# A change to a kernel

A Trainium2 kernel in raw Bass. Each change is traced through the code before it is run; then its result is given, and at the end why.

## The inputs

From the reference program:

~~~python
kernel_name = 'mk_gnn_resnorm_d4_gnn_r16_9bc49c'
~~~

The reference program's inputs, by name, type and shape:

~~~text
x: float32 [3125, 128]
src: int32 [50000]
dst: int32 [50000]
edge_attr_128: float32 [50000, 128]
edge_weight: float32 [50000]
L0_gnn_W1: float32 [128, 128]
L0_gnn_b1: float32 [128]
L0_gnn_W2: float32 [128, 128]
L0_gnn_b2: float32 [128]
L0_gnn_W3: float32 [128, 128]
L0_gnn_b3: float32 [128]
L1_gnn_weight_l: float32 [128, 128]
L1_gnn_weight_r: float32 [128, 128]
L1_gnn_att: float32 [1, 4, 32]
L1_gnn_bias: float32 [128]
L2_gnn_W_f: float32 [384, 128]
L2_gnn_b_f: float32 [128]
L2_gnn_W_s: float32 [384, 128]
L2_gnn_b_s: float32 [128]
L3_gnn_conv_W: float32 [10, 128, 128]
L3_gnn_conv_b: float32 [10, 128]
L3_gnn_ln_g: float32 [10, 128]
L3_gnn_ln_b: float32 [10, 128]
L3_gnn_res_W: float32 [128, 128]
L3_gnn_res_b: float32 [128]
L3_gnn_res_g: float32 [128]
L3_gnn_res_beta: float32 [128]
~~~

## The kernel

This version passes the check below. Parts that the changes do not touch are left out, as marked.

~~~python
import numpy as np
import concourse.bass as bass
from concourse import mybir
F32 = mybir.dt.float32
I32 = mybir.dt.int32
BF16 = mybir.dt.bfloat16
ALU = mybir.AluOpType
ACT = mybir.ActivationFunctionType
AX = mybir.AxisListType
N = 3125
E = 50000
D = 128
T = 125
NS = N // T
G = 25
NG = N // G
Q = 4
EB = 128 * Q
UM = -(-E // EB) + NG
UM += -UM % 4
PARTS = 3
UT = UM + 8
ER = T
EC = E // ER
BIG = 1.0e6
def wait_alone(eng, c, sem, value):
    eng.wait_ge(sem, value)
    eng.sem_inc(c["ticks"], 1)
class Order:
    def __init__(self, eng, sem):
        self.eng, self.sem, self.n, self.base = eng, sem, 0, 0
    def link(self, ins):
        ins.then_inc(self.sem, 1)
        self.n += 1
        self.eng.wait_ge(self.sem, self.base + self.n)
class Semaphores:
    def __init__(self, nc):
        self.nc, self.taken, self.c, self.stages = nc, [], {}, 0
    def take(self, name):
        self.taken.append(self.nc.alloc_semaphore(name))
        return self.taken[-1]
    def begin(self, c):
# ... lines 43 to 45 left out
    def end(self):
        self.nc.clear_and_free_semaphores(self.taken)
        self.nc.all_engine_barrier()
        self.taken = []
        self.begin(self.c)
# ... lines 51 to 57 stand in the diff
        "gat": nc.dram_tensor("gat_out", [N, D], F32).ap(),
        "p_dst": nc.dram_tensor("gate_target_rows", [PARTS, N, 2 * D], BF16).ap(),
        "p_src": nc.dram_tensor("gate_source_rows", [N, 2 * D], F32).ap(),
    }
def constants(nc, c):
    s_c = c["sems"].take("constants_step")
    with nc.Block() as block:
        @block.gpsimd
        def _(pool):
# ... lines 67 to 72 left out
            o.link(nc.gpsimd.tensor_copy(c["ramp"][:, :], c["ramp_i"][:, :]))
            o.link(nc.gpsimd.tensor_copy(c["lane"][:, :], c["lane_i"][:, :]))
            o.link(nc.gpsimd.affine_select(out=c["ident"][:, :], in_=c["ident"][:, :], compare_op=ALU.not_equal,
                                           fill=1.0, base=0, pattern=[[-1, 128]], channel_multiplier=1))
def prepare(nc, c, d, x_src, x_dst, x_w):
    s_ld = c["sems"].take("edge_inputs_loaded")
    s_st = c["sems"].take("edge_list_stored")
    s_v = c["sems"].take("prepare_vector_step")
    s_p = c["sems"].take("prepare_pool_step")
    s_il = c["sems"].take("edge_list_interleaved")
    s_row = c["sems"].take("search_rows_gathered")
    s_ask = c["sems"].take("search_rows_known")
    s_in = c["sems"].take("prepare_matmul_operand")
    s_mm = c["sems"].take("prepare_matmul_done")
    s_tab = c["sems"].take("block_tables_ready")
    s_blk = [c["sems"].take(f"edge_blocks_loaded_{k}") for k in range(2)]
    def sb(name, shape, dt=F32):
        return ctx.enter_context(nc.sbuf_tensor(name, shape, dt))
    from contextlib import ExitStack
    with ExitStack() as ctx:
# ... lines 93 to 97 left out
        below = sb("rows_below", [ER, NG + 1])
# ... lines 99 to 107 left out
        before = sb("earlier_groups", [NG, NG])
# ... lines 109 to 112 left out
        base = sb("group_first_block", [NG, 1])
# ... lines 114 to 122 left out
        ps = ctx.enter_context(nc.psum_tensor("prep_psum", [128, 2, 512], F32))
# ... lines 124 to 127 left out
        block = ctx.enter_context(nc.Block())
# ... lines 129 to 138 left out
        def _(sp):
            sp.dma_start(ei[:, 0, :], x_src.rearrange("(p c) -> p c", p=ER)).then_inc(s_ld, 16)
            sp.dma_start(ei[:, 1, :], x_dst.rearrange("(p c) -> p c", p=ER)).then_inc(s_ld, 16)
            sp.dma_start(ei[:, 2, :], x_w.bitcast(I32).rearrange("(p c) -> p c", p=ER)).then_inc(s_ld, 16)
            sp.wait_ge(s_il, 1)
            sp.dma_start(d["edges"][0:E, :].rearrange("(p c) w -> p (c w)", p=ER), el[:, :, :].rearrange("p c w -> p (c w)")).then_inc(s_st, 16)
            sp.dma_start(d["edges"][E:E + EB, :].rearrange("(p c) w -> p (c w)", p=128), pad[:, :, :].rearrange("p c w -> p (c w)")).then_inc(s_st, 16)
            load_blocks(sp, 0)
        @block.scalar
        def _(act):
            load_blocks(act, 1)
# ... lines 150 to 164 left out
            o.link(nc.gpsimd.tensor_scalar(thrp[:, :], c["lane"][0:NG + 1, :], float(G), 0.0, ALU.mult, ALU.add))
# ... lines 166 to 193 left out
        def _(dve):
# ... lines 195 to 220 left out
            o.link(vec.tensor_scalar(hits[0:1, 0:UM], c["ramp"][0:1, 0:UM], prs[:, 0:1], 0.0, ALU.is_lt, ALU.add, accum_out=prs[:, 1:2]))
            o.link(vec.tensor_copy(c["pairs_i"][:, :], prs[:, 1:2]))
            o.link(vec.tensor_scalar(prs[:, 0:1], ps[0:1, 1, 0:1], 0.25, -0.5, ALU.mult, ALU.add))
            o.link(vec.tensor_scalar(hits[0:1, 0:UM], c["ramp"][0:1, 0:UM], prs[:, 0:1], 0.0, ALU.is_lt, ALU.add, accum_out=prs[:, 1:2]))
# ... lines 225 to 228 left out
            vec.tensor_scalar(begun[:, :], c["ramp"][0:NG, 0:UT], base[:, 0:1], None, ALU.is_ge).then_inc(s_in, 1)
# ... lines 230 to 236 left out
            o.link(vec.tensor_copy(c["group_i"][:, :], gof[0:1, :]))
            vec.tensor_copy(e0i[:, :], e0f[0:1, :]).then_inc(s_tab, 1)
            vec.memset(c["goes_on"][:, 0:1], 0.0)
            o.link(vec.tensor_tensor(c["goes_on"][:, 1:UT], gof[:, 1:UT], gof[:, 0:UT - 1], ALU.is_equal))
# ... lines 241 to 246 left out
            vec.tensor_copy(c["e_w"][:, :].bitcast(I32), meta[:, :, 2])
# ... lines 248 to 261 left out
            o.link(vec.tensor_tensor(dl[:, :].rearrange("p (u q) -> p u q", q=Q), dl[:, :].rearrange("p (u q) -> p u q", q=Q),
                                     gof[:, :].unsqueeze(2).to_broadcast([128, UT, Q]), ALU.subtract))
            o.link(vec.tensor_scalar(tmp[:, :], dl[:, :], 0.0, None, ALU.is_ge))
            o.link(vec.scalar_tensor_tensor(tmp[:, :], dl[:, :], float(G), tmp[:, :], ALU.is_lt, ALU.mult))
            qq = c["e_cell"]
# ... lines 267 to 363 stand in the diff
        def sb(name, shape, dt=F32):
            return ctx.enter_context(nc.sbuf_tensor(name, shape, dt))
        sums = sb("degree_parts", [NG, NS * G])
        deg = sb("degree", [NG, G])
# ... lines 368 to 370 left out
        s_ld = c["sems"].take("degree_parts_loaded")
        s_v = c["sems"].take("degree_vector_step")
        s_a = c["sems"].take("degree_root_ready")
        s_o = c["sems"].take("dinv_ready")
        s_st = c["sems"].take("dinv_stored")
        s_bk = c["sems"].take("dinv_loaded")
        s_in = c["sems"].take("degree_guarded_ready")
# ... lines 378 to 384 stand in the diff
            with nc.allow_non_contiguous_dma(reason="3125 values, once"):
                sp.dma_start(c["dinv_n"][:, :], d["dinv"].rearrange("(s r) -> r s", r=T)).then_inc(s_bk, 16)
            sp.dma_start(c["dinv_b"][:, :], d["dinv"].unsqueeze(0).to_broadcast([128, N])).then_inc(s_bk, 16)
            sp.wait_ge(s_bk, 32)
        @block.scalar
        def _(act):
            act.wait_ge(s_in, 1)
            nc.scalar.activation(y[:, :], safe[:, :], ACT.Sqrt).then_inc(s_a, 1)
        @block.vector
# ... lines 394 to 400 stand in the diff
            dve.wait_ge(s_a, 1)
            o.link(vec.reciprocal(y[:, :], y[:, :]))
            o.link(vec.tensor_tensor(z[:, :], y[:, :], y[:, :], ALU.mult))
            o.link(vec.tensor_tensor(z[:, :], z[:, :], safe[:, :], ALU.mult))
            o.link(vec.tensor_scalar(z[:, :], z[:, :], -0.5, 1.5, ALU.mult, ALU.add))
            o.link(vec.tensor_tensor(y[:, :], y[:, :], z[:, :], ALU.mult))
            vec.scalar_tensor_tensor(y[:, :], deg[:, :], 0.0, y[:, :], ALU.is_gt, ALU.mult).then_inc(s_o, 1)
def shared_tensors(nc):
    def sb(name, shape, dt=F32):
        return nc.alloc_sbuf_tensor(name, shape, dt)
    return {
        "sems": Semaphores(nc),
        "ramp_i": sb("ramp_i", [128, 640], I32), "ramp": sb("ramp", [128, 640]),
        "lane_i": sb("lane_i", [128, 1], I32), "lane": sb("lane", [128, 1]),
        "ones": sb("ones", [128, 128]), "ident": sb("ident", [128, 128]), "mean_w": sb("mean_w", [128, 128]),
        "pairs_i": sb("block_pairs", [1, 1], I32), "quads_i": sb("block_quads", [1, 1], I32), "group_i": sb("block_group_i", [1, UT], I32),
        "goes_on": sb("block_goes_on", [128, UT]), "self_at": sb("block_self_at", [128, UT]),
        "first_i": sb("block_first_edge", [1, UT], I32),
# ... lines 419 to 424 stand in the diff
BLK = 20
NB = NG // BLK
# ... lines 427 to 430 left out
HEADS, HF = 4, 32
SLOPE = 0.2
LOG_EXP = "natural_log_exp_and_others"
def scope(nc, stack):
    def sb(name, shape, dt=F32):
        return stack.enter_context(nc.sbuf_tensor(name, shape, dt))
# ... lines 437 to 442 stand in the diff
        sb, pb = scope(nc, ctx)
        xn = sb(tag + "_nodes", [T, NS, D])
        bt = sb(tag + "_bias", [128, 1])
        pt = pb(tag + "_transposed", [128, 2, 4, 128])
        s_ld, s_t, s_c = (c["sems"].take(f"{tag}_{n}") for n in ("loaded", "tiles_transposed", "tiles_copied"))
        block = ctx.enter_context(nc.Block())
        @block.sync
        def _(sp):
            sp.dma_start(xn[:, :, :], x.rearrange("(s r) f -> r s f", r=T)).then_inc(s_ld, 16)
            if bias is not None:
                with nc.allow_non_contiguous_dma(reason="one value to a partition"):
                    sp.dma_start(bt[:, :], bias.unsqueeze(1)).then_inc(s_ld, 16)
            if then is not None:
                then(sp)
        @block.tensor
        def _(pe):
            pe.wait_ge(s_ld, 16 if bias is None else 32)
            for s in range(NS):
                if s % 4 == 0 and s >= 8:
                    pe.wait_ge(s_c, s // 4 - 1)
                t = nc.tensor.transpose(pt[:, s // 4 % 2, s % 4, 0:T], xn[:, s, :], c["ident"][0:T, 0:T])
                if s % 4 == 3 or s == NS - 1:
                    t.then_inc(s_t, 1)
# ... lines 466 to 475 left out
PER = 18
SPANS = [(g, min(PER, NG - g)) for g in range(0, NG, PER)]
NSP = len(SPANS)
# ... lines 479 to 481 left out
class Layers:
    def __init__(self, nc, c, ctx, tag, weights, vectors, norm):
        sb, _ = scope(nc, ctx)
        self.tag, self.norm, self.weights, self.vectors = tag, norm, weights, vectors
        self.L = L = len(weights)
# ... lines 487 to 499 stand in the diff
        for r, v in enumerate(self.vectors):
            for l in range(len(v)):
                sp.dma_start(self.rows[r * self.L + l:r * self.L + l + 1, :], v[l].unsqueeze(0)).then_inc(self.s_w, 16)
        self.load(sp, d, 0)
        self.load(sp, d, 1)
def gcn_layers(nc, c, d, ly):
    from contextlib import ExitStack
    L, tag, norm, w, ring, nv = ly.L, ly.tag, ly.norm, ly.w, ly.ring, ly.nv
    with ExitStack() as ctx:
        sb, pb = scope(nc, ctx)
# ... lines 510 to 525 left out
            c["sems"].take(f"{tag}_{n}") for n in names)
        blocks = [(l, b, SPANS[b][0] * G, SPANS[b][1] * G) for l in range(L) for b in range(NSP)]
        block = ctx.enter_context(nc.Block())
        @block.sync
        def _(sp):
            for n in range(2, len(blocks)):
                sp.wait_ge(s_bs, n - 1)
                ly.load(sp, d, n)
        @block.tensor
        def _(pe):
# ... lines 536 to 551 left out
            def variance(n):
                cols = blocks[n][3]
                pe.wait_ge(s_sq, n + 1)
                nc.tensor.matmul(mp[:, 1, 0:cols], c["mean_w"][:, :], sq[:, 0:cols], start=True, stop=True).then_inc(s_vr, 1)
            multiply(0, 0)
            multiply(0, 1)
            for n, (l, b, _, cols) in enumerate(blocks):
                pe.wait_ge(ly.s_a[n % 2], (n // 2 + 1) * 16)
                if n >= 2:
                    pe.wait_ge(s_br, n - 1)
                for s in range(NS):
                    if b == 0:
                        for k in range(NSP):
                            if s == READY[k][0]:
# ... lines 566 to 572 stand in the diff
                    if n >= 1 and s == MUL_AT and blocks[n - 1][0] + 1 < L:
                        multiply(blocks[n - 1][0] + 1, blocks[n - 1][1])
                m.then_inc(s_bs, 1)
# ... lines 576 to 578 left out
        def _(act):
            act.wait_ge(s_vec, 1)
            act.wait_ge(s_e, 1)
            for n, (l, b, c0, cols) in enumerate(blocks):
                row = [vecs[:, r * L + l:r * L + l + 1] for r in range(nv)]
                yk = y[:, n % 2, 0:cols]
                if not norm:
                    act.wait_ge(s_br, n + 1)
                    nc.scalar.activation(c["h_t"][:, c0:c0 + cols], yk, ACT.Relu, bias=row[0]).then_inc(s_out, 1)
# ... lines 588 to 590 left out
                nc.scalar.activation(sq[:, 0:cols], yk, ACT.Square, bias=row[0]).then_inc(s_sq, 1)
# ... lines 592 to 640 left out
        sb, pb = scope(nc, ctx)
# ... lines 642 to 645 left out
        s_v, s_v2, s_sum, s_mn, s_ct, s_sq, s_vr, s_dv, s_out, s_e = (c["sems"].take(f"{tag}_{n}") for n in (
            "vec_step", "act_step", "sum_ready", "mean_ready", "centred", "squares_ready", "variance_ready", "deviation_ready", "out", "eps_ready"))
        block = ctx.enter_context(nc.Block())
        @block.sync
        def _(sp):
            if meanwhile is not None:
                meanwhile(sp)
# ... lines 653 to 712 left out
        sb, pb = scope(nc, ctx)
# ... lines 714 to 718 left out
        split = sb(tag + "_parts", [T, PARTS, NS, width], BF16)
# ... lines 720 to 725 left out
        s_w, s_v, s_n, s_b, s_mm, s_o, s_st, s_pt, s_rest = (c["sems"].take(f"{tag}_{n}") for n in (
            "loaded", "vec_step", "weights_ready", "bias_cleared", "tile_multiplied", "rows_ready", "rows_stored", "part_ready", "rest_ready"))
        NRUN = -(-NS // per)
        loads = sum(len(ws) + len(bs) for ws, bs, _ in tables)
        block = ctx.enter_context(nc.Block())
# ... lines 731 to 746 left out
        def _(act):
            for p in range(PARTS):
                for k, ch in enumerate(chunks):
                    if p == 0:
                        act.wait_ge(s_o, min(NRUN, -(-ch.stop // per)))
                    else:
                        act.wait_ge(s_rest, (p - 1) * len(chunks) + k + 1)
                    nc.scalar.copy(split[:, p, ch, :], out[:, 0, ch, :]).then_inc(s_pt, 1)
# ... lines 755 to 777 left out
        def _(pe):
            pe.wait_ge(s_n, 1)
            for m, (t, s0, n) in enumerate(runs):
                if m >= 2:
                    pe.wait_ge(s_o, m - 1)
                for s in range(n):
                    i = nc.tensor.matmul(ps[:, m % 2, s, :], c["x_t"][:, (s0 + s) * T:(s0 + s + 1) * T], w[:, t, :], start=True, stop=True)
                i.then_inc(s_mm, 1)
# ... lines 786 to 810 left out
def attention(nc, c, d, att):
    from contextlib import ExitStack
    with ExitStack() as ctx:
        sb, pb = scope(nc, ctx)
        NH = HEADS * G
        QH = Q * HEADS
        HW = HF + 1
# ... lines 818 to 840 left out
        run = sb("running_max", [G, 2, HEADS])
        part = sb("running_sums", [G, 2, HEADS, HW])
# ... lines 843 to 853 left out
        p_a = pb("block_sum_psum", [128, 512])
# ... lines 855 to 859 left out
         s_msg, s_A, s_rm, s_ch, s_ex, s_t2, s_run, s_sg, s_si, s_O) = (c["sems"].take("att_" + n) for n in names)
        s_g = [c["sems"].take(f"att_sources_gathered_{k}") for k in range(4)]
        s_hl = [c["sems"].take(f"att_group_rows_loaded_{k}") for k in range(4)]
        s_st = [c["sems"].take(f"att_group_out_stored_{k}") for k in range(2)]
        block = ctx.enter_context(nc.Block())
# ... lines 865 to 983 left out
            vec.tensor_scalar(begins[:, :], c["goes_on"][:, :], -NEG, NEG, ALU.mult, ALU.add).then_inc(s_bg, 1)
            dve.wait_ge(s_bg, 1)
            def onehots(i, b):
                vec.tensor_tensor(oh[:, b % 4, :, :], c["ramp"][:, 0:G].unsqueeze(1).to_broadcast([128, Q, G]),
                                  c["e_dst"][:, bass.ds((i * 4 + b) * Q, Q)].unsqueeze(2).to_broadcast([128, Q, G]), ALU.is_equal).then_inc(s_oh, 1)
# ... lines 989 to 1046 left out
        sb, pb = scope(nc, ctx)
# ... lines 1048 to 1063 left out
        cur = sb("gate_group_sum", [128, 2, G])
# ... lines 1065 to 1067 left out
        p_a = pb("gate_sum_psum", [128, 512])
        names = ("weights_loaded", "weights_negated", "pool_step", "index_copied", "onehot_raw", "onehot", "onehot_t", "onehot_t_copied",
                 "edge_t", "edge_t_copied", "core_sum", "core_sum_read", "core_abs", "core_exp", "log", "softplus", "gate", "messages", "block_sum", "group_sum")
        (s_w, s_wn, s_p, s_ix, s_or, s_oh, s_T, s_oht, s_eT, s_et, s_z, s_zr, s_ab, s_ex, s_ln, s_sp, s_gt, s_msg, s_A, s_O) = (
            c["sems"].take("gate_" + n) for n in names)
        s_g = [c["sems"].take(f"gate_sources_gathered_{k}") for k in range(4)]
        s_hl = [c["sems"].take(f"gate_group_rows_loaded_{k}") for k in range(4)]
        s_e = [c["sems"].take(f"gate_edges_loaded_{k}") for k in range(4)]
        s_st = [c["sems"].take(f"gate_group_sum_stored_{k}") for k in range(2)]
        block = ctx.enter_context(nc.Block())
        @block.gpsimd
        def _(pool):
            nc.gpsimd.tensor_copy(ident_b[:, :], c["ident"][:, :]).then_inc(s_p, 1)
            gather_blocks(pool, nc, c, d["p_src"], idx, xj, s_ix, s_g, s_zr)
# ... lines 1082 to 1178 left out
            def onehots(i, b):
                vec.tensor_tensor(oh[:, b % 4, :, :], c["ramp"][:, 0:G].unsqueeze(1).to_broadcast([128, Q, G]),
                                  c["e_dst"][:, bass.ds((i * 4 + b) * Q, Q)].unsqueeze(2).to_broadcast([128, Q, G]), ALU.is_equal).then_inc(s_or, 1)
                dve.wait_ge(s_or, done(i, b))
                vec.tensor_copy(ohb[:, b % 4, :, :].rearrange("p q (a n) -> p q a n", a=PARTS),
                                oh[:, b % 4, :, :].unsqueeze(2).to_broadcast([128, Q, PARTS, G])).then_inc(s_oh, 1)
# ... lines 1185 to 1208 left out
                    vec.scalar_tensor_tensor(cur[:, j % 2, :], cur[:, 1 - j % 2, :], c["goes_on"][:, bass.ds(i * 4 + b - 1, 1)], p_a[:, 0:G],
                                             ALU.mult, ALU.add).then_inc(s_O, 1)
# ... lines 1211 to 1214 left out
        sb, pb = scope(nc, ctx)
# ... lines 1216 to 1222 left out
        s_ld, s_y, s_b, s_mn, s_ct, s_sq, s_vr, s_dv, s_v, s_nm, s_e, s_o = (c["sems"].take("res_" + n) for n in (
            "loaded", "multiplied", "biased", "mean_ready", "centred", "squares_ready", "variance_ready", "deviation_ready",
            "act_step", "normed", "eps_ready", "out"))
        block = ctx.enter_context(nc.Block())
        @block.sync
        def _(sp):
            sp.dma_start(w[:, :], w_res).then_inc(s_ld, 16)
            with nc.allow_non_contiguous_dma(reason="one value to a partition"):
                for r, row in enumerate((b_res, g_res, beta_res)):
                    sp.dma_start(vecs[:, r:r + 1], row.unsqueeze(1)).then_inc(s_ld, 16)
# ... lines 1233 to 1269 left out
        def _(dve):
            nc.vector.memset(eps[:, :], EPS).then_inc(s_e, 1)
            for b, (c0, n) in enumerate(COLS):
                cols = slice(c0, c0 + n)
                dve.wait_ge(s_mn, b + 1)
                nc.vector.tensor_tensor(y[:, cols], y[:, cols], mp[:, 0, b % 2, 0:n], ALU.subtract).then_inc(s_ct, 1)
                dve.wait_ge(s_dv, b + 1)
                nc.vector.tensor_tensor(y[:, cols], y[:, cols], sq[:, b % 2, 0:n], ALU.mult).then_inc(s_nm, 1)
def store_nodes(nc, c, out):
    from contextlib import ExitStack
    with ExitStack() as ctx:
# ... lines 1281 to 1286 left out
        def _(pe):
            for s in range(NS):
                if s % 4 == 0 and s >= 8:
                    pe.wait_ge(s_c, s // 4 - 1)
                t = nc.tensor.transpose(pt[:, s // 4 % 2, s % 4, :], c["x_t"][:, s * T:(s + 1) * T], c["ident"][:, :])
                if s % 4 == 3 or s == NS - 1:
                    t.then_inc(s_t, 1)
        @block.vector
        def _(dve):
            for q in range(-(-NS // 4)):
                n = min(4, NS - 4 * q)
                dve.wait_ge(s_t, q + 1)
                nc.vector.tensor_copy(on[:, 4 * q:4 * q + n, :], pt[:, q % 2, 0:n, :]).then_inc(s_c, 1)
        @block.sync
        def _(sp):
            sp.wait_ge(s_c, -(-NS // 4))
            sp.dma_start(out.rearrange("(s r) f -> r s f", r=T), on[:, :, :]).then_inc(s_st, 16)
            sp.wait_ge(s_st, 16)
def graph_network(nc, a, out):
    from contextlib import ExitStack
    c = shared_tensors(nc)
    c["sems"].begin(c)
# ... lines 1309 to 1314 stand in the diff
    with ExitStack() as ctx:
        ly = Layers(nc, c, ctx, "gcn", [a[f"L0_gnn_W{i}"] for i in (1, 2, 3)], [[a[f"L0_gnn_b{i}"] for i in (1, 2, 3)]], False)
        load_transposed(nc, c, "x", a["x"], c["x_t"], then=lambda sp: ly.begin(sp, d))
# ... lines 1318 to 1332 left out
    L = a["L3_gnn_conv_W"].shape[0]
    rows = {n: [a["L3_gnn_" + n][l] for l in range(L)] for n in ("conv_W", "conv_b", "ln_g", "ln_b")}
# ... lines 1335 to 1338 left out
    with nc.sbuf_tensor("identity_branch", [128, N], F32) as branch:
# ... lines 1340 to 1364 left out
~~~

## The check

Each version is built for the chip and then run in the instruction-level simulator with its race detector on. The run must end, and the outputs must be finite and agree with the reference within bounds. A version can fail by a data race, a semaphore race, a deadlock, NaN or inf, wrong values, a read of memory that it has not written, or a refusal by the build. The simulator fills memory that was never written with NaN and refuses most reads of bytes that still belong to an earlier tile.

## Change 1, to the kernel above

~~~diff
--- before.py
+++ after.py
@@ -51,7 +51,7 @@
 def dram_scratch(nc):
     return {
         "edges": nc.dram_tensor("edge_list", [E + EB, 4], I32).ap(),
-        "adj": nc.dram_tensor("adjacency", [NG, 128, NS * G], F32).ap(),
+        "adj": nc.dram_tensor("adjacency", [NBK, T + 1, NS * BW], F32).ap(),
         "dinv": nc.dram_tensor("dinv_row", [N], F32).ap(),
         "h_l": nc.dram_tensor("gat_target_rows", [PARTS, N, D], BF16).ap(),
         "h_r": nc.dram_tensor("gat_source_rows", [N, D], F32).ap(),
@@ -267,97 +267,6 @@
             o.link(vec.scalar_tensor_tensor(qq[:, :], sq[:, :], float(G), dl[:, :], ALU.mult, ALU.add))
             o.link(vec.scalar_tensor_tensor(qq[:, :], qq[:, :], 1.0, tmp[:, :], ALU.add, ALU.mult))
             o.link(vec.tensor_scalar(qq[:, :], qq[:, :], -1.0, None, ALU.add))
-def build_adjacency(nc, c, d):
-    from contextlib import ExitStack
-    with ExitStack() as ctx:
-        def sb(name, shape, dt=F32):
-            return ctx.enter_context(nc.sbuf_tensor(name, shape, dt))
-        H1 = 13 * G
-        H2 = NS * G - H1
-        ohr = sb("source_onehot", [128, 2, Q, 128])
-        cell = sb("weighted_cell", [128, 2, Q, NS * G])
-        selfd = sb("self_loop_distance", [128, NS * G])
-        selfi = sb("self_loop_distance_i", [128, NS * G], I32)
-        part = sb("adjacency_part", [128, 2, NS * G])
-        cur = sb("adjacency_tile", [128, 2, NS * G])
-        acc = [ctx.enter_context(nc.psum_tensor(f"adjacency_sum_{k}", [128, 2, 512], F32)) for k in range(2)]
-        s_p = c["sems"].take("build_pool_step")
-        s_oh = [c["sems"].take(f"onehots_ready_{k}") for k in range(2)]
-        s_mm = [c["sems"].take(f"adjacency_summed_{k}") for k in range(2)]
-        s_pf = [c["sems"].take(f"adjacency_sum_read_{k}") for k in range(2)]
-        s_cur = [c["sems"].take(f"adjacency_tile_ready_{k}") for k in range(2)]
-        s_st = [c["sems"].take(f"adjacency_tile_stored_{k}") for k in range(2)]
-        block = ctx.enter_context(nc.Block())
-        def pair_count(eng):
-            return eng.value_load(c["pairs_i"][0:1, 0:1], min_val=1, max_val=UM // 2)
-        @block.gpsimd
-        def _(pool):
-            o = Order(pool, s_p)
-            nc.gpsimd.iota(selfi[:, :], [[T, NS], [-1, G]], base=0, channel_multiplier=1)
-            nc.gpsimd.memset(ohr[:, :, :, :], 0.0)
-            nc.gpsimd.memset(cur[:, :, :], 0.0)
-            o.link(nc.gpsimd.memset(part[:, :, :], 0.0))
-            nc.gpsimd.memset(ohr[:, :, :, T:T + 1], 1.0)
-            o.link(nc.gpsimd.tensor_copy(selfd[:, :], selfi[:, :]))
-            o.link(nc.gpsimd.affine_select(out=selfd[:, :], in_=selfd[:, :], compare_op=ALU.is_gt, fill=-3 * BIG,
-                                           base=T, pattern=[[0, NS * G]], channel_multiplier=-1))
-        @block.vector
-        def _(dve):
-            vec = nc.vector
-            def onehots(u, k):
-                for q in range(Q):
-                    col = bass.ds(u * Q + q, 1)
-                    vec.tensor_scalar(ohr[:, k, q, 0:T], c["ramp"][:, 0:T], c["e_row"][:, col], None, ALU.is_equal)
-                    last = vec.tensor_scalar(cell[:, k, q, :], c["ramp"][:, 0:NS * G], c["e_cell"][:, col],
-                                             c["e_w"][:, col], ALU.is_equal, ALU.mult)
-                last.then_inc(s_oh[k], 1)
-            def finish(i, u, k):
-                dve.wait_ge(s_mm[k], i + 1)
-                vec.scalar_tensor_tensor(part[:, k, 0:H1], selfd[:, 0:H1], c["self_at"][:, bass.ds(u, 1)],
-                                         acc[k][:, 0, 0:H1], ALU.is_equal, ALU.add)
-                vec.scalar_tensor_tensor(part[:, k, H1:], selfd[:, H1:], c["self_at"][:, bass.ds(u, 1)],
-                                         acc[k][:, 1, 0:H2], ALU.is_equal, ALU.add).then_inc(s_pf[k], 1)
-                dve.wait_ge(s_pf[k], i + 2)
-                dve.wait_ge(s_st[k], (i + 1) * 16)
-                dve.wait_ge(s_cur[1 - k], i + 1 + k)
-                vec.scalar_tensor_tensor(cur[:, k, :], cur[:, 1 - k, :], c["goes_on"][:, bass.ds(u, 1)],
-                                         part[:, k, :], ALU.mult, ALU.add).then_inc(s_cur[k], 1)
-            dve.wait_ge(s_p, 3)
-            for k in range(2):
-                dve.sem_inc(s_pf[k], 1)
-                dve.sem_inc(s_cur[k], 1)
-            pairs = pair_count(dve)
-            onehots(0, 0)
-            with dve.Fori(0, pairs) as i:
-                onehots(2 * i + 1, 1)
-                finish(i, 2 * i, 0)
-                onehots(2 * i + 2, 0)
-                finish(i, 2 * i + 1, 1)
-        @block.tensor
-        def _(pe):
-            pe.wait_ge(s_p, 3)
-            pairs = pair_count(pe)
-            with pe.Fori(0, pairs) as i:
-                for k in range(2):
-                    pe.wait_ge(s_oh[k], i + 1)
-                    pe.wait_ge(s_pf[k], i + 1)
-                    for q in range(Q):
-                        nc.tensor.matmul(acc[k][:, 0, 0:H1], ohr[:, k, q, :], cell[:, k, q, 0:H1], start=q == 0, stop=q == Q - 1)
-                        last = nc.tensor.matmul(acc[k][:, 1, 0:H2], ohr[:, k, q, :], cell[:, k, q, H1:], start=q == 0, stop=q == Q - 1)
-                    last.then_inc(s_mm[k], 1)
-        @block.sync
-        def _(sp):
-            pairs = pair_count(sp)
-            for k in range(2):
-                sp.sem_inc(s_st[k], 16)
-            with sp.Fori(0, pairs) as i:
-                for k in range(2):
-                    g = sp.value_load(c["group_i"][0:1, bass.ds(2 * i + k, 1)], min_val=0, max_val=NG - 1)
-                    wait_alone(sp, c, s_cur[k], i + 2)
-                    wait_alone(sp, c, s_st[1 - k], (i + 1 + k) * 16)
-                    sp.dma_start(d["adj"][bass.ds(g, 1), :, :].rearrange("o p c -> (o p) c"), cur[:, k, :]).then_inc(s_st[k], 16)
-            for k in range(2):
-                wait_alone(sp, c, s_st[k], (pairs + 1) * 16)
 def degrees(nc, c, d):
     from contextlib import ExitStack
     with ExitStack() as ctx:
@@ -378,7 +287,11 @@
         block = ctx.enter_context(nc.Block())
         @block.sync
         def _(sp):
-            sp.dma_start(sums[:, :], d["adj"][:, T, :]).then_inc(s_ld, 16)
+            with nc.allow_non_contiguous_dma(reason="one row of each block"):
+                for b in range(NBK):
+                    n = min(BW // G, NG - b * (BW // G))
+                    sp.dma_start(sums[b * (BW // G):b * (BW // G) + n, :].rearrange("g (s j) -> g s j", j=G),
+                                 d["adj"][b, T, :].rearrange("(s g j) -> g s j", s=NS, j=G)[0:n, :, :]).then_inc(s_ld, 16)
             sp.wait_ge(s_o, 1)
             sp.dma_start(d["dinv"].rearrange("(g j) -> g j", j=G), y[:, :]).then_inc(s_st, 16)
             sp.wait_ge(s_st, 16)
@@ -394,7 +307,7 @@
         def _(dve):
             o = Order(dve, s_v)
             vec = nc.vector
-            dve.wait_ge(s_ld, 16)
+            dve.wait_ge(s_ld, 16 * NBK)
             o.link(vec.tensor_reduce(deg[:, :], sums[:, :].rearrange("g (s j) -> g j s", j=G), AX.X, ALU.add))
             o.link(vec.tensor_scalar(deg[:, :], deg[:, :], 1.0, None, ALU.add))
             vec.tensor_scalar(safe[:, :], deg[:, :], 1e-30, None, ALU.max).then_inc(s_in, 1)
@@ -419,6 +332,8 @@
         "e_idx": sb("edge_src", [128, UT * Q], I32), "e_w": sb("edge_w", [128, UT * Q]),
         "e_row": sb("edge_src_row", [128, UT * Q]), "e_dst": sb("edge_dst_local", [128, UT * Q]),
         "e_cell": sb("edge_cell", [128, UT * Q]),
+        "pair_row": sb("pair_src_row", [128, KB]), "pair_cell": sb("pair_cell", [128, KB]), "pair_w": sb("pair_w", [128, KB]), "pair_goes_on": sb("pair_goes_on", [128, KB]),
+        "pair_column": sb("pair_column", [1, KB], I32), "blocks_needed": sb("blocks_needed", [1, NSTEP], I32), "group_pairs": sb("group_pairs", [1, NGB], I32),
         "dinv_n": sb("dinv_nodes", [T, NS]), "dinv_b": sb("dinv_all", [128, N]),
         "x_t": sb("x_t", [128, N]), "h_t": sb("h_t", [128, N]),
     }
@@ -437,6 +352,342 @@
     def pb(name, shape, dt=F32):
         return stack.enter_context(nc.psum_tensor(name, shape, dt))
     return sb, pb
+GB = 9
+UE = 128 - GB
+NU = -(-E // UE)
+UTL = -(-NU // 128)
+FULL = E // UE - 128 * (UTL - 1)
+LAST = E - UE * (E // UE)
+NGB = -(-N // GB)
+BW = 450
+NBK = -(-N // BW)
+GPB = BW // GB
+CELLS = NS * GB
+STEP = 8
+KB = NU + NGB - 1
+KB += -KB % STEP
+NSTEP = KB // STEP
+HALF = KB // 2
+GCH = [(g, min(128, NGB - 1 - g)) for g in range(0, NGB - 1, 128)]
+NCH = len(GCH)
+OUTSIDE = 4000
+def edge_path(nc, c, x_src, x_dst, x_w):
+    from contextlib import ExitStack
+    with ExitStack() as ctx:
+        sb, pb = scope(nc, ctx)
+        src_i = sb("unit_src_i", [128, UTL, UE], I32)
+        dst_i = sb("unit_dst_i", [128, UTL, UE], I32)
+        w_u = sb("unit_w", [128, UTL, 128])
+        src_f = sb("unit_src", [128, UTL, UE])
+        dst_f = sb("unit_dst", [128, UTL, UE])
+        tile = sb("unit_src_tile", [128, UTL, UE])
+        tile_i = sb("unit_src_tile_i", [128, UTL, UE], I32)
+        part = sb("unit_src_part", [128, UTL, UE])
+        row_u = sb("unit_src_row", [128, UTL, 128])
+        cell_u = sb("unit_cell", [128, UTL, 128])
+        lanes = sb("unit_of_lane", [128, UTL])
+        node_i = sb("own_node_i", [128, 2, NCH, GB], I32)
+        node = sb("own_node", [128, 2, NCH, GB])
+        ntile = sb("own_node_tile", [128, 2, NCH, GB])
+        ntile_i = sb("own_node_tile_i", [128, 2, NCH, GB], I32)
+        npart = sb("own_node_part", [128, 2, NCH, GB])
+        nrow = sb("own_node_row", [128, 2, NCH, GB])
+        ncell = sb("own_node_cell", [128, 2, NCH, GB])
+        own_row = sb("own_row_steps", [128, NCH, 128])
+        own_cell = sb("own_cell_steps", [128, NCH, 128])
+        own_w = sb("own_weights", [128, NCH, 128])
+        own_0 = sb("own_first", [1, 3, 128])
+        all_k = sb("every_pair", [1, KB])
+        first_k = sb("first_pair", [1, KB])
+        ramp_i = sb("path_ramp_i", [128, KB], I32)
+        ramp = sb("path_ramp", [128, KB])
+        ends_i = sb("group_ends_i", [128, NGB], I32)
+        ends = sb("group_ends", [128, NGB])
+        below = sb("units_below", [128, UTL, NGB])
+        after = sb("pairs_up_to_group", [128, NCH])
+        passed = sb("group_passed", [128, NCH, KB])
+        fresh = sb("group_entered", [128, NCH, KB])
+        steps = sb("address_steps", [1, 2, NCH * 128])
+        step_c = sb("address_step_of_group", [128, 2 * NCH])
+        unit = sb("unit_of_pair", [128, 2, HALF])
+        pick = sb("unit_picked", [128, UTL, KB])
+        shift = sb("group_cell_shift", [128, 2, HALF])
+        p_a = pb("path_psum_a", [128, 2, 512])
+        p_b = pb("path_psum_b", [128, 2, 512])
+        p_c = pb("path_psum_c", [128, 2, 512])
+        p_s = pb("path_count_psum", [128, 512])
+        p_x = pb("path_small_psum", [128, 512])
+        names = ("dst_loaded", "src_loaded", "w_loaded", "pads_written", "ramps_ready", "pool_step", "step_rows_ready", "step_columns_summed",
+                 "step_columns_ready", "vector_step", "units_compared", "units_counted", "groups_passed", "groups_entered", "pairs_grouped", "entries_summed",
+                 "entries_read", "pair_units_ready", "picks_ready", "addresses_summed", "addresses_read", "rows_ready", "cells_ready", "own_ready",
+                 "row_picked", "cell_picked", "w_picked")
+        (s_ld, s_ls, s_lw, s_pad, s_rm, s_p, s_st, s_sc, s_sv, s_v, s_bl, s_cn, s_ps, s_fr, s_gr, s_en, s_er, s_un, s_pk, s_so, s_sr, s_row, s_cell, s_own,
+         s_pr, s_pc, s_pw) = (c["sems"].take("path_" + n) for n in names)
+        halves = [slice(0, HALF), slice(HALF, KB)]
+        cut, mid = UE * 128 * (UTL - 1), UE * (E // UE)
+        block = ctx.enter_context(nc.Block())
+        def split(t):
+            return t[:, :].rearrange("p (a b) -> p a b", a=2)
+        @block.sync
+        def _(sp):
+            sp.wait_ge(s_pad, 1)
+            for row, x, sem in ((dst_i, x_dst, s_ld), (src_i, x_src, s_ls), (w_u, x_w, s_lw)):
+                sp.dma_start(row[:, 0:UTL - 1, 0:UE], x[0:cut].rearrange("(t p e) -> p t e", p=128, e=UE)).then_inc(sem, 16)
+                sp.dma_start(row[0:FULL, UTL - 1, 0:UE], x[cut:mid].rearrange("(p e) -> p e", e=UE)).then_inc(sem, 16)
+                sp.dma_start(row[FULL:FULL + 1, UTL - 1, 0:LAST], x[mid:E].unsqueeze(0)).then_inc(sem, 16)
+        @block.gpsimd
+        def _(pool):
+            o = Order(pool, s_p)
+            g = nc.gpsimd
+            g.memset(dst_i[:, UTL - 1, :], OUTSIDE)
+            g.memset(src_i[:, UTL - 1, :], 0)
+            o.link(g.memset(w_u[:, :, :], 0.0))
+            pool.sem_inc(s_pad, 1)
+            g.iota(ends_i[:, :], [[GB, NGB]], base=GB, channel_multiplier=0)
+            o.link(g.iota(ramp_i[:, :], [[1, KB]], base=0, channel_multiplier=0))
+            g.tensor_copy(ends[:, :], ends_i[:, :])
+            for t in range(UTL):
+                g.tensor_scalar(lanes[:, t:t + 1], c["lane"][:, 0:1], 128.0 * t, None, ALU.add)
+            g.tensor_copy(ramp[:, :], ramp_i[:, :]).then_inc(s_rm, 1)
+            g.memset(steps[:, 0, :], float(GB))
+            o.link(g.memset(steps[:, 1, :], 0.0))
+            g.memset(steps[:, 1, GPB - 1:NGB - 1:GPB], 1.0)
+            g.memset(steps[:, 0, 2 * GPB - 1:NGB - 1:2 * GPB], float(GB - 2 * BW)).then_inc(s_st, 1)
+            g.memset(row_u[:, :, :], 0.0)
+            g.memset(cell_u[:, :, :], 0.0)
+            g.iota(node_i[:, 0, :, :], [[GB * 128, NCH], [1, GB]], base=0, channel_multiplier=GB)
+            o.link(g.iota(node_i[:, 1, :, :], [[GB * 128, NCH], [1, GB]], base=GB, channel_multiplier=GB))
+            for t in (own_row, own_cell, own_w):
+                g.memset(t[:, :, :], 0.0)
+            g.memset(own_0[:, :, :], 0.0)
+            g.memset(all_k[:, :], 1.0)
+            g.memset(first_k[:, :], 0.0)
+            o.link(g.tensor_copy(node[:, :, :, :], node_i[:, :, :, :]))
+            g.memset(first_k[:, 0:1], 1.0)
+            o.link(g.tensor_scalar(ntile[:, :, :, :], node[:, :, :, :], 1.0 / T, None, ALU.mult))
+            o.link(g.tensor_copy(ntile_i[:, :, :, :], ntile[:, :, :, :]))
+            o.link(g.tensor_copy(ntile[:, :, :, :], ntile_i[:, :, :, :]))
+            o.link(g.tensor_scalar(npart[:, :, :, :], ntile[:, :, :, :], float(T), None, ALU.mult))
+            o.link(g.tensor_tensor(nrow[:, :, :, :], node[:, :, :, :], npart[:, :, :, :], ALU.subtract))
+            o.link(g.tensor_scalar(npart[:, :, :, :], nrow[:, :, :, :], 0.0, None, ALU.is_lt))
+            o.link(g.tensor_tensor(ntile[:, :, :, :], ntile[:, :, :, :], npart[:, :, :, :], ALU.subtract))
+            o.link(g.tensor_scalar(npart[:, :, :, :], nrow[:, :, :, :], float(T), None, ALU.is_ge))
+            o.link(g.tensor_tensor(ntile[:, :, :, :], ntile[:, :, :, :], npart[:, :, :, :], ALU.add))
+            o.link(g.tensor_scalar(npart[:, :, :, :], ntile[:, :, :, :], float(T), None, ALU.mult))
+            o.link(g.tensor_tensor(nrow[:, :, :, :], node[:, :, :, :], npart[:, :, :, :], ALU.subtract))
+            o.link(g.tensor_scalar(npart[:, :, :, :], node[:, :, :, :], float(NS), None, ALU.mult))
+            o.link(g.tensor_tensor(ncell[:, :, :, :], npart[:, :, :, :], ntile[:, :, :, :], ALU.add))
+            g.tensor_tensor(own_row[:, :, UE:128], nrow[:, 1, :, :], nrow[:, 0, :, :], ALU.subtract)
+            g.tensor_tensor(own_cell[:, :, UE:128], ncell[:, 1, :, :], ncell[:, 0, :, :], ALU.subtract)
+            g.tensor_scalar(own_w[:, :, UE:128], node[:, 1, :, :], float(N), None, ALU.is_lt)
+            g.tensor_copy(own_0[:, 0, UE:128], nrow[0:1, 0, 0, :])
+            g.tensor_copy(own_0[:, 1, UE:128], ncell[0:1, 0, 0, :])
+            g.memset(own_0[:, 2, UE:128], 1.0).then_inc(s_own, 1)
+            pool.wait_ge(s_ls, 48)
+            o.link(g.tensor_copy(src_f[:, :, :], src_i[:, :, :]))
+            o.link(g.tensor_scalar(tile[:, :, :], src_f[:, :, :], 1.0 / T, None, ALU.mult))
+            o.link(g.tensor_copy(tile_i[:, :, :], tile[:, :, :]))
+            o.link(g.tensor_copy(tile[:, :, :], tile_i[:, :, :]))
+            o.link(g.tensor_scalar(part[:, :, :], tile[:, :, :], float(T), None, ALU.mult))
+            o.link(g.tensor_tensor(row_u[:, :, 0:UE], src_f[:, :, :], part[:, :, :], ALU.subtract))
+            o.link(g.tensor_scalar(part[:, :, :], row_u[:, :, 0:UE], 0.0, None, ALU.is_lt))
+            o.link(g.tensor_tensor(tile[:, :, :], tile[:, :, :], part[:, :, :], ALU.subtract))
+            o.link(g.tensor_scalar(part[:, :, :], row_u[:, :, 0:UE], float(T), None, ALU.is_ge))
+            o.link(g.tensor_tensor(tile[:, :, :], tile[:, :, :], part[:, :, :], ALU.add))
+            o.link(g.tensor_scalar(part[:, :, :], tile[:, :, :], float(T), None, ALU.mult))
+            g.tensor_tensor(row_u[:, :, 0:UE], src_f[:, :, :], part[:, :, :], ALU.subtract).then_inc(s_row, 1)
+            pool.wait_ge(s_bl, 1)
+            pool.wait_ge(s_row, 1)
+            o.link(g.tensor_scalar(part[:, :, :], dst_f[:, :, :], float(NS), None, ALU.mult))
+            g.tensor_tensor(cell_u[:, :, 0:UE], part[:, :, :], tile[:, :, :], ALU.add).then_inc(s_cell, 1)
+        @block.tensor
+        def _(pe):
+            pe.wait_ge(s_st, 1)
+            for r in range(2):
+                for k in range(NCH):
+                    m = nc.tensor.matmul(p_x[:, r * NCH + k:r * NCH + k + 1], steps[:, r, k * 128:(k + 1) * 128], c["ones"][0:1, 0:1], start=True, stop=True)
+            m.then_inc(s_sc, 1)
+            pe.wait_ge(s_bl, 1)
+            for k, (g, n) in enumerate(GCH):
+                for t in range(UTL):
+                    m = nc.tensor.matmul(p_s[0:n, k:k + 1], below[:, t, g:g + n], c["ones"][:, 0:1], start=t == 0, stop=t == UTL - 1)
+            m.then_inc(s_cn, 1)
+            def summed(out, weight, of):
+                for h, cols in enumerate(halves):
+                    for k, (g, n) in enumerate(GCH):
+                        m = nc.tensor.matmul(out[:, h, 0:HALF], weight(k, n), of[0:n, k, cols], start=k == 0, stop=k == NCH - 1)
+                return m
+            pe.wait_ge(s_ps, 1)
+            summed(p_a, lambda k, n: c["ones"][0:n, :], passed).then_inc(s_gr, 1)
+            pe.wait_ge(s_fr, 1)
+            summed(p_c, lambda k, n: c["ones"][0:n, :], fresh).then_inc(s_en, 1)
+            pe.wait_ge(s_sv, 1)
+            summed(p_b[0:1, :, :], lambda k, n: step_c[0:n, k:k + 1], passed)
+            for k, (g, n) in enumerate(GCH):
+                nc.tensor.matmul(p_x[0:1, 0:NSTEP], step_c[0:n, NCH + k:NCH + k + 1], passed[0:n, k, STEP - 1::STEP], start=k == 0, stop=k == NCH - 1)
+            for t in range(UTL):
+                m = nc.tensor.matmul(p_x[0:1, NSTEP:NSTEP + NGB], c["ones"][:, 0:1], below[:, t, :], start=t == 0, stop=t == UTL - 1)
+            m.then_inc(s_so, 1)
+            def picked(out, rows, own, of, at, begin, sem):
+                for h, cols in enumerate(halves):
+                    for t in range(UTL):
+                        nc.tensor.matmul(out[:, h, 0:HALF], rows[:, t, :], pick[:, t, cols], start=t == 0, stop=False)
+                    for k, (g, n) in enumerate(GCH):
+                        nc.tensor.matmul(out[:, h, 0:HALF], own[0:n, k, :], of[0:n, k, cols], start=False, stop=False)
+                    m = nc.tensor.matmul(out[:, h, 0:HALF], own_0[:, at, :], begin[:, cols], start=False, stop=True)
+                m.then_inc(sem, 1)
+            pe.wait_ge(s_own, 1)
+            pe.wait_ge(s_pk, 1)
+            pe.wait_ge(s_un, 1)
+            pe.wait_ge(s_row, 1)
+            picked(p_a, row_u, own_row, passed, 0, all_k, s_pr)
+            pe.wait_ge(s_lw, 48)
+            pe.wait_ge(s_er, 1)
+            picked(p_c, w_u, own_w, fresh, 2, first_k, s_pw)
+            pe.wait_ge(s_cell, 1)
+            pe.wait_ge(s_sr, 1)
+            picked(p_b, cell_u, own_cell, passed, 1, all_k, s_pc)
+        @block.scalar
+        def _(act):
+            act.wait_ge(s_pr, 1)
+            nc.scalar.copy(split(c["pair_row"]), p_a[:, :, 0:HALF])
+            act.wait_ge(s_pw, 1)
+            nc.scalar.copy(split(c["pair_w"]), p_c[:, :, 0:HALF])
+        @block.vector
+        def _(dve):
+            o = Order(dve, s_v)
+            vec = nc.vector
+            dve.wait_ge(s_rm, 1)
+            dve.wait_ge(s_sc, 1)
+            vec.tensor_copy(step_c[:, :], p_x[:, 0:2 * NCH]).then_inc(s_sv, 1)
+            dve.wait_ge(s_ld, 48)
+            o.link(vec.tensor_copy(dst_f[:, :, :], dst_i[:, :, :]))
+            for t in range(UTL):
+                i = vec.tensor_scalar(below[:, t, :], ends[:, :], dst_f[:, t, UE - 1:UE], None, ALU.is_gt)
+            i.then_inc(s_bl, 1)
+            dve.wait_ge(s_cn, 1)
+            for k, (g, n) in enumerate(GCH):
+                o.link(vec.scalar_tensor_tensor(after[0:n, k:k + 1], c["lane"][0:n, 0:1], float(g + 1), p_s[0:n, k:k + 1], ALU.add, ALU.add))
+            for k, (g, n) in enumerate(GCH):
+                i = vec.tensor_scalar(passed[0:n, k, :], ramp[0:n, :], after[0:n, k:k + 1], None, ALU.is_ge)
+            i.then_inc(s_ps, 1)
+            for k, (g, n) in enumerate(GCH):
+                i = vec.tensor_scalar(fresh[0:n, k, :], ramp[0:n, :], after[0:n, k:k + 1], None, ALU.is_equal)
+            i.then_inc(s_fr, 1)
+            dve.wait_ge(s_gr, 1)
+            vec.tensor_scalar(shift[:, :, :], p_a[:, :, 0:HALF], -float(CELLS), None, ALU.mult)
+            vec.tensor_tensor(unit[:, :, :], split(ramp), p_a[:, :, 0:HALF], ALU.subtract).then_inc(s_un, 1)
+            dve.wait_ge(s_un, 1)
+            for t in range(UTL):
+                i = vec.tensor_scalar(pick[:, t, :], unit[:, :, :].rearrange("p a b -> p (a b)"), lanes[:, t:t + 1], None, ALU.is_equal)
+            i.then_inc(s_pk, 1)
+            dve.wait_ge(s_en, 1)
+            o.link(vec.tensor_scalar(split(c["pair_goes_on"]), p_c[:, :, 0:HALF], -1.0, 1.0, ALU.mult, ALU.add))
+            vec.memset(c["pair_goes_on"][:, 0:1], 0.0).then_inc(s_er, 1)
+            dve.wait_ge(s_so, 1)
+            vec.tensor_copy(split(c["pair_column"]), p_b[0:1, :, 0:HALF])
+            vec.tensor_scalar(c["blocks_needed"][:, :], p_x[0:1, 0:NSTEP], 1.0, None, ALU.add)
+            o.link(vec.scalar_tensor_tensor(c["group_pairs"][:, :], ramp[0:1, 0:NGB], 1.0, p_x[0:1, NSTEP:NSTEP + NGB], ALU.add, ALU.add))
+            vec.memset(c["group_pairs"][:, NGB - 1:NGB], KB).then_inc(s_sr, 1)
+            dve.wait_ge(s_pc, 1)
+            vec.tensor_tensor(split(c["pair_cell"]), p_b[:, :, 0:HALF], shift[:, :, :], ALU.add)
+def build_adjacency(nc, c, d):
+    from contextlib import ExitStack
+    with ExitStack() as ctx:
+        sb, pb = scope(nc, ctx)
+        RING = 2 * STEP
+        ROWS = T + 1
+        BYPOOL = 6
+        ohr = sb("source_onehot", [128, RING, 128])
+        cell = sb("weighted_cell", [128, RING, CELLS])
+        run = sb("group_cells", [ROWS, RING, NS, GB])
+        stg = sb("adjacency_block", [ROWS, NS, 2 * BW])
+        acc = pb("adjacency_sum", [128, 2, STEP // 2, 512])
+        names = ("pool_step", "source_onehots", "pool_cells", "vector_cells", "run_cleared", "pairs_summed", "pairs_added", "pairs_placed", "blocks_free")
+        s_p, s_row, s_cp, s_cd, s_v, s_mm, s_add, s_pl, s_bk = (c["sems"].take("build_" + n) for n in names)
+        s_st = c["sems"].take("build_block_stored")
+        block = ctx.enter_context(nc.Block())
+        def weigh(eng, k):
+            return eng.tensor_scalar(cell[:, k % RING, :], c["ramp"][:, 0:CELLS], c["pair_cell"][:, k:k + 1], c["pair_w"][:, k:k + 1], ALU.is_equal, ALU.mult)
+        @block.gpsimd
+        def _(pool):
+            o = Order(pool, s_p)
+            g = nc.gpsimd
+            o.link(g.memset(ohr[:, :, :], 0.0))
+            o.link(g.memset(ohr[:, :, T:T + 1], 1.0))
+            for i in range(NSTEP):
+                if i >= 2:
+                    pool.wait_ge(s_mm, STEP * (i - 1))
+                for k in range(i * STEP, (i + 1) * STEP):
+                    m = g.tensor_scalar(ohr[:, k % RING, 0:T], c["ramp"][:, 0:T], c["pair_row"][:, k:k + 1], None, ALU.is_equal)
+                m.then_inc(s_row, 1)
+                for k in range(i * STEP, i * STEP + BYPOOL):
+                    m = weigh(g, k)
+                m.then_inc(s_cp, 1)
+        @block.vector
+        def _(dve):
+            vec = nc.vector
+            vec.memset(run[:, RING - 1, :, :], 0.0).then_inc(s_v, 1)
+            dve.wait_ge(s_v, 1)
+            def weighted(i):
+                if i >= 2:
+                    dve.wait_ge(s_mm, STEP * (i - 1))
+                for k in range(i * STEP + BYPOOL, (i + 1) * STEP):
+                    m = weigh(vec, k)
+                m.then_inc(s_cd, 1)
+            weighted(0)
+            for i in range(NSTEP):
+                if i + 1 < NSTEP:
+                    weighted(i + 1)
+                for j in range(STEP):
+                    k = i * STEP + j
+                    if j % 2 == 0:
+                        dve.wait_ge(s_mm, k + 2)
+                    if k >= 1:
+                        dve.wait_ge(s_add, k)
+                    if k >= RING:
+                        dve.wait_ge(s_pl, k - RING + 1)
+                    at = j % 2 * CELLS
+                    vec.scalar_tensor_tensor(run[:, k % RING, :, :], run[:, (k - 1) % RING, :, :], c["pair_goes_on"][0:ROWS, k:k + 1],
+                                             acc[0:ROWS, i % 2, j // 2, at:at + CELLS].rearrange("p (n s) -> p s n", s=NS), ALU.mult, ALU.add).then_inc(s_add, 1)
+        @block.tensor
+        def _(pe):
+            pe.wait_ge(s_p, 2)
+            for i in range(NSTEP):
+                pe.wait_ge(s_row, i + 1)
+                pe.wait_ge(s_cp, i + 1)
+                pe.wait_ge(s_cd, i + 1)
+                for j in range(STEP):
+                    k = i * STEP + j
+                    if j % 2 == 0 and i >= 2:
+                        pe.wait_ge(s_add, k - 2 * STEP + 2)
+                    at = j % 2 * CELLS
+                    nc.tensor.matmul(acc[0:ROWS, i % 2, j // 2, at:at + CELLS], ohr[:, k % RING, 0:ROWS], cell[:, k % RING, :], start=True, stop=True).then_inc(s_mm, 1)
+        @block.scalar
+        def _(act):
+            act.sem_inc(s_bk, 2)
+            for i in range(NSTEP):
+                need = act.value_load(c["blocks_needed"][0:1, i:i + 1], min_val=1, max_val=NBK)
+                columns = [act.value_load(c["pair_column"][0:1, i * STEP + j:i * STEP + j + 1], min_val=0, max_val=2 * BW - GB) for j in range(STEP)]
+                wait_alone(act, c, s_bk, need)
+                for j in range(STEP):
+                    k = i * STEP + j
+                    wait_alone(act, c, s_add, k + 1)
+                    if k >= 1:
+                        wait_alone(act, c, s_pl, k)
+                    nc.scalar.copy(stg[:, :, bass.ds(columns[j], GB)], run[:, k % RING, :, :]).then_inc(s_pl, 1)
+        @block.sync
+        def _(sp):
+            for b in range(NBK):
+                g = min(NGB, (b + 1) * GPB) - 1
+                pairs = sp.value_load(c["group_pairs"][0:1, g:g + 1], min_val=1, max_val=KB)
+                wait_alone(sp, c, s_pl, pairs)
+                n = min(BW, NGB * GB - b * BW)
+                at = b % 2 * BW
+                with nc.allow_non_contiguous_dma(reason="rows of half a buffer"):
+                    sp.dma_start(d["adj"][b, :, :].rearrange("p (s n) -> p s n", s=NS)[:, :, 0:n], stg[:, :, at:at + n]).then_inc(s_st, 16)
+                sp.wait_ge(s_st, 16 * (b + 1))
+                sp.sem_inc(s_bk, 1)
 def load_transposed(nc, c, tag, x, out, bias=None, then=None):
     from contextlib import ExitStack
     with ExitStack() as ctx:
@@ -487,13 +738,12 @@
         self.nv = len(vectors)
         self.w = sb(tag + "_weights", [128, L, D])
         self.rows = sb(tag + "_vector_rows", [self.nv * L, D])
-        self.ring = sb(tag + "_adjacency", [128, 2, PER, NS * G])
+        self.ring = sb(tag + "_adjacency", [T, 2, NS, BW])
         self.s_w = c["sems"].take(tag + "_weights_loaded")
         self.s_a = [c["sems"].take(f"{tag}_adjacency_loaded_{k}") for k in range(2)]
         self.loads = 16 * (L + sum(len(v) for v in vectors))
     def load(self, sp, d, n):
-        g, m = SPANS[n % NSP]
-        sp.dma_start(self.ring[:, n % 2, 0:m, :], d["adj"][g:g + m, :, :].rearrange("g p c -> p g c")).then_inc(self.s_a[n % 2], 16)
+        sp.dma_start(self.ring[:, n % 2, :, :].rearrange("p s n -> p (s n)"), d["adj"][n % NSP, 0:T, :]).then_inc(self.s_a[n % 2], 16)
     def begin(self, sp, d):
         for l in range(self.L):
             sp.dma_start(self.w[:, l, :], self.weights[l]).then_inc(self.s_w, 16)
@@ -566,7 +816,7 @@
                                 pe.wait_ge(s_hs, l * NSP + k + 1)
                                 if l == 0 and k + 2 < NSP:
                                     multiply(0, k + 2)
-                    m = nc.tensor.matmul(op[:, n % 2, 0:cols], h[:, l % 2, s, :], ring[0:T, n % 2, 0:cols // G, s * G:(s + 1) * G],
+                    m = nc.tensor.matmul(op[:, n % 2, 0:cols], h[:, l % 2, s, :], ring[:, n % 2, s, 0:cols],
                                          start=s == 0, stop=s == NS - 1)
                     if norm and n >= 1 and s == VAR_AT:
                         variance(n - 1)
@@ -1309,6 +1559,7 @@
     d = dram_scratch(nc)
     constants(nc, c)
     prepare(nc, c, d, a["src"], a["dst"], a["edge_weight"])
+    edge_path(nc, c, a["src"], a["dst"], a["edge_weight"])
     build_adjacency(nc, c, d)
     degrees(nc, c, d)
     c["sems"].end()
~~~

### Trace

1. Hunks in order.
 - `adj` becomes `[NBK, T + 1, NS * BW]`, in DRAM.
 - The old `build_adjacency` goes, with its self-loop term and semaphores.
 - `degrees`: one load becomes `NBK` loads on `s_ld`, waited as `16 * NBK`.
 - `shared_tensors`: seven new `pair_*`, `blocks_needed` and `group_pairs` tensors.
 - New constants, `edge_path` (8 PSUM banks, 27 semaphores) and a new `build_adjacency` (8 banks, 10 semaphores).
 - `Layers.ring` becomes `[T, 2, NS, BW]`, loaded from one block, and the GCN matmul's moving operand changes to match.
 - `edge_path` is called after `prepare`.

2. Constants. UE=119, NU=421, UTL=4, FULL=420-384=36, LAST=20. NGB=348, NBK=7, GPB=50, CELLS=225. KB=421+347=768, NSTEP=96, HALF=384. GCH is (0,128), (128,128), (256,91). NSP=7 equals NBK, and PER*G=450=BW.

3. Space in `build_adjacency`, per partition.
 - Shared tensors, rounded to 32 B: ramps 5120, lanes 64, three matrices 1536, counts 64, four UT rows 3712, five edge arrays 18560. New pair arrays 12288+3072+384+1408=17152. `dinv_n` 128, three N rows 37536. Sum 83872.
 - Local: `ohr` 8192, `cell` 14400, `run` 14400, `stg` 25*900*4=90000. Sum 126992.
 - The total is 210864 against about 208 KiB, so it fits with about 2,000 bytes left. `edge_path` needs about 88 KB locally and fits. PSUM is 2+2+2+1+1=8 banks, then 2*4=8 banks.

4. Input loads. `pool.sem_inc(s_pad, 1)` follows a link on the last pad memset, and `sp.wait_ge(s_pad, 1)` precedes the DMAs. Three DMAs per semaphore give 48, and every consumer waits for 48. The slices are 45696, 4284=36*119 and 20, which sum to 50000. Closed.

5. Is the path right? `below` compares `ends` with each unit's last destination. The partial unit and the padding units hold 4000 there, so they never count. `after[g]` = g+1+count, strictly increasing. The last pair is 347+420=767. `unit` = k minus the groups passed, so it moves by unit or by group. Closed for sorted destinations.

6. PSUM reuse in `edge_path`.
 - `p_a` is read for `shift` and `unit`, then `s_un` gates `picked(p_a...)`.
 - `p_c` is read for `pair_goes_on`, then `s_er` gates the weights.
 - `p_b` and `p_x` are read before `s_sr`, and the cells wait on it. The first `p_x` read is closed by `s_sv`.
 - Accumulation groups sharing a bank run one after another, so no `first_mm` clears an open group (the Trainium skill, "PSUM — Partial Sum Buffer").

7. Own lanes 119 to 127. `own_row` and `own_cell` are per-group steps summed over `passed`. For weights, `own_w[:, :, UE:128]` is 1 where node < 3125, and it is multiplied by `fresh`. `own_0[:, 2, UE:128]` is 1 and is multiplied by `first_k`. So `pair_w` is 1 in each valid own lane at the first pair of each group, and 0 at its later pairs. For group 347, nodes 3123 and 3124 get 1 and the rest get 0. This puts the self loop into the adjacency as an ordinary lane.

8. Build ring and banks. For k=0, `run[15]` was cleared and waited through `s_v`. For k=16, PE waits `s_add >= 2`, so both pairs of that bank are consumed before the rewrite. VectorE waits `s_mm >= k+2`, so both matmuls of a bank are finished before it reads. At k=767, an odd pair, the wait at 766 asked for 768, which is reached. `ohr` and `cell` slots wait `STEP * (i - 1)`: at i=2 that is 8, freeing slots 0 to 7. `run` slots wait on `s_pl`. No conflict.

9. Block buffers. A step writing block b needs `s_bk >= b+1`, and `s_bk` is 2 plus the blocks stored, so block b-2 is stored. A block has at least 50 pairs, so a step of 8 never spans three. SP waits on `group_pairs`, all earlier than the blocked step. Columns stay at 9g mod 900, at most 891. No cycle. ScalarE makes 9 `value_load` calls a step for 96 steps. Whether the builder recycles those registers is not in the printed lines.

10. DRAM coverage. The last store has n=min(450, 3132-2700)=432, so columns 432 to 449 of each s in block 6 are never written. `load` copies all of `d["adj"][6, 0:T, :]`. Does anything consume them? The matmul reads `ring[:, n % 2, s, 0:cols]` with cols=17*25=425, so no arithmetic touches them. The copy moves unwritten bytes into unused columns. Whether the check objects to the copy alone is unsettled, and it stays a possible fault.

11. Degrees indexing. Block 6 takes n=min(18, 125-108)=17 groups of 25 and reads only written columns. `16 * NBK`=112 matches seven DMAs. Closed.

12. What does row T hold? `o.link(g.memset(ohr[:, :, T:T + 1], 1.0))` sets column 125 to 1 in all 128 lanes, and the loop rewrites only `0:T`. The matmul takes `ohr[:, k % RING, 0:ROWS]`, so row 125 sums `cell` over all 128 lanes, own lanes included. By step 7 each node's own lane adds 1. Row 125 is therefore the edge weights plus 1.

13. What did the old row T hold? Its self term was `selfd == self_at`, and the affine_select filled partitions with p >= T by -3*BIG, so row 125 carried edge weights only. `degrees` then added the self loop with `tensor_scalar(deg, deg, 1.0, None, ALU.add)`. That line is unchanged context in the diff.

14. Does anything cancel the second 1? `tensor_reduce` sums row 125 over s, and the self entry sits in exactly one s. No line clears lanes 119 to 127 of column 125, and none removes the 1. So deg = edge weights + 2, where the passing version has edge weights + 1. There are 16 edges per node on average, so if the weights are near one half, `deg` is about 10 in place of 9. `dinv` shifts by about 5 percent, more for nodes of low degree, and the normalised entries by about 10 percent. The shift varies by node, so a later normalisation does not remove it. All values stay finite.

15. Ranking. Certain on every schedule: the self loop is counted twice in the degree, giving finite wrong values. Possible only: an objection to copying the unwritten columns of block 6, or a builder limit on registers or on the about 2,000 spare bytes. Ordering, banks and semaphores close. The forecast is a run that ends, with outputs away from the reference.

Verdict before the run: it gives wrong values (chance of passing: 8 in 100).

### Result

The version produced NaN or inf.

~~~text
NonfiniteError: adjacency has 56250 nan elements, 4%
~~~

## Trying a fix

Step 10 found it: the message's 56250 NaN are 125 rows of 25 segments, each with columns 432 to 449 of block 6. The load must take only `cols`, which the matmul reads. Steps 12 to 14 name a separate fault: `degrees` must drop its own 1.0.

~~~diff
--- before.py
+++ after.py
@@ -310,5 +310,4 @@
             dve.wait_ge(s_ld, 16 * NBK)
             o.link(vec.tensor_reduce(deg[:, :], sums[:, :].rearrange("g (s j) -> g j s", j=G), AX.X, ALU.add))
-            o.link(vec.tensor_scalar(deg[:, :], deg[:, :], 1.0, None, ALU.add))
             vec.tensor_scalar(safe[:, :], deg[:, :], 1e-30, None, ALU.max).then_inc(s_in, 1)
             dve.wait_ge(s_a, 1)
@@ -744,5 +743,6 @@
         self.loads = 16 * (L + sum(len(v) for v in vectors))
     def load(self, sp, d, n):
-        sp.dma_start(self.ring[:, n % 2, :, :].rearrange("p s n -> p (s n)"), d["adj"][n % NSP, 0:T, :]).then_inc(self.s_a[n % 2], 16)
+        m = SPANS[n % NSP][1] * G
+        sp.dma_start(self.ring[:, n % 2, :, 0:m], d["adj"][n % NSP, 0:T, :].rearrange("p (s n) -> p s n", s=NS)[:, :, 0:m]).then_inc(self.s_a[n % 2], 16)
     def begin(self, sp, d):
         for l in range(self.L):
~~~

Block 6 now loads 425 columns per segment, all inside the 432 stored, and the matmul reads the same 425. The load keeps one increment of 16, so no wait changes. Row T already holds each node's self loop, so the reduced sum is the degree. Dropping one link is safe because `Order` counts its own links. The remaining risk is a later fault the NaN hid, such as wrong values or a space limit in the other phases. Chance of passing: 87 in 100.

The patched version passed the check.

The run confirms that the two hunks together pass; neither was run alone, nor was the patched version on a chip. The second hunk, in `load`, cures the read of unwritten bytes and gives up none of the change. "The load must take only `cols`" is too strong: storing all `BW` columns of block 6 would also leave nothing unwritten. That the second 1.0 alone fails the check is not shown.

## Why change 1 failed

The deciding rule comes from the check's text, which fails "a read of memory that it has not written": a DMA copy is such a read even if no arithmetic uses the bytes. Here it was reported as NaN, because the simulator fills memory that was never written with NaN. Before the change `cur[:, k, :]` filled a group's whole tile of `adj`, so whole-tile loads were safe. A chip would copy leftover bytes that nothing uses. For the degree, the old row `T` left the self loop out, so one added 1.0 was right; the new row holds it already.

The trace in hindsight. Step 10 found the place and the 18 columns, then left it "unsettled", and step 15 ranked it as possible only. It allowed that unused columns might escape the check, although the check's text lists a read of unwritten memory as a failure. The store's `[:, :, 0:n]` against the load's whole row was enough, on every schedule.

Steps 12 to 14 name a second fault, and the arithmetic holds. The patched version removes that addition and passes. Its numerical effect in the failing version was not run, because the NaN stopped it first. It would be real on a chip too. The forecast ranked this later fault first.

Step 9 says a block has at least 50 pairs; block 6 has only 48 groups, so its bound is 48. The conclusion stands.

To carry over. When a scratch tensor's layout changes, compare the exact extent of each store with each DMA load of the same bytes, above all in a last, partial block. Under this check, a copy of columns that nothing wrote fails even if no later instruction uses them. When a sum starts to include a term, look for the line that still adds it afterwards.
